# A change to a kernel

A Trainium2 kernel in Tile. Each change is traced through the code before it is run; then its result is given, and at the end why.

## The reference

~~~python
import numpy as np
import jax
import jax.numpy as jnp
def _softmax(x, axis=-1):
    return jax.nn.softmax(x, axis=axis)
def _gelu(x):
    return jax.nn.gelu(x, approximate=True)
def _silu(x):
    return jax.nn.silu(x)
def _sigmoid(x):
    return jax.nn.sigmoid(x)
def _layernorm(x, axis=-1, eps=1e-05):
    m = jnp.mean(x, axis=axis, keepdims=True)
    v = jnp.var(x, axis=axis, keepdims=True)
    return (x - m) / jnp.sqrt(v + eps)
def _scatter_add(tgt, idx, src, axis=0):
    return tgt.at[idx].add(src)
def _segment_sum(src, seg, n):
    return jax.ops.segment_sum(src, seg, n)
kernel_name = 'mk_cond_resid_d1_seqx_r2_4806c4'
def setup_inputs(seed: int=0):
    np.random.seed(seed)
    _w = jnp.asarray
    def _rec_inputs():
        import jax
        import jax.numpy as jnp
        _rk = jax.random.key(seed)
        x = 0.000341 + 1 * jax.random.normal(jax.random.fold_in(_rk, 1), (4, 1024, 512), jnp.float32)
        _lenS = 1024 - jax.random.randint(jax.random.fold_in(_rk, 7), (4,), 0, max(1, 1024 // 4) + 1, jnp.int32)
        _lenS2 = 1024 - jax.random.randint(jax.random.fold_in(_rk, 8), (4,), 0, max(1, 1024 // 4) + 1, jnp.int32)
        cond_512 = -0.003599 + 1.01223 * jax.random.normal(jax.random.fold_in(_rk, 11), (4, 256), jnp.float32)
        return (x, cond_512)
    x, cond_512 = _rec_inputs()
    def _L0_cond_setup():
        import jax, jax.numpy as jnp
        import numpy as np
        B, L, D = (8, 1024, 512)
        key = jax.random.key(seed)
        k0, k1, k2, k3 = jax.random.split(key, 4)
        hidden0 = jax.random.normal(k0, (B, D // 2), dtype=jnp.float32)
        hidden1 = jax.random.normal(k1, (B, D // 2), dtype=jnp.float32)
        x = jax.random.normal(k2, (B, L, D), dtype=jnp.float32)
        W = jax.random.normal(k3, (3 * D, D), dtype=jnp.float32) * (1.0 / np.sqrt(3 * D))
        b = jnp.zeros((D,), dtype=jnp.float32)
        return {'hidden0': hidden0, 'hidden1': hidden1, 'x': x, 'W': W, 'b': b}
    _L0_cond_all = _L0_cond_setup()
    _L0_cond_in = {k: v for k, v in _L0_cond_all.items() if k in ('W', 'b')}
    del _L0_cond_all
    return {'x': x, 'cond_512': cond_512, 'L0_cond_W': _L0_cond_in['W'], 'L0_cond_b': _L0_cond_in['b']}
def reference(x, cond_512, L0_cond_W, L0_cond_b):
    import jax
    import jax.numpy as jnp
    def _L0_cond_ref(hidden0, hidden1, x, W, b):
        import jax, jax.numpy as jnp
        import numpy as np
        B, L, D = (8, 1024, 512)
        hidden = jnp.concatenate([hidden0, hidden1], axis=-1)
        x_mean = jnp.mean(x, axis=1, keepdims=True)
        ones_L = jnp.ones((1, L, 1), dtype=x.dtype)
        fused = jnp.concatenate([x, x_mean * ones_L, hidden[:, None, :] * ones_L], axis=-1)
        relation = jax.nn.relu(jnp.einsum('bld,do->blo', fused, W) + b)
        return relation
    x = x + _L0_cond_ref(cond_512, cond_512, x, L0_cond_W, L0_cond_b)
    return x
_drawn_inputs = setup_inputs
def setup_inputs(seed=0):
    import zlib
    import numpy as np
    out = dict(_drawn_inputs(seed))
    spreads = {'L0_cond_b': (0.0, 0.1)}
    factors = {}
    for name, (base, spread) in spreads.items():
        noise = np.random.default_rng([zlib.crc32(name.encode()), seed]).standard_normal(out[name].shape)
        drawn = base * np.exp(spread * noise) if base else spread * noise
        out[name] = jnp.asarray(drawn.astype(out[name].dtype))
    for name, factor in factors.items():
        out[name] = (out[name] * factor).astype(out[name].dtype)
    return out
~~~

## The kernel

This version passes the check below.

~~~python
from contextlib import ExitStack
import concourse.bass as bass
import concourse.tile as tile
from concourse import mybir
from concourse.masks import make_identity
from concourse._compat import with_exitstack
F32 = mybir.dt.float32
F32R = mybir.dt.float32r
BF16 = mybir.dt.bfloat16
AF = mybir.ActivationFunctionType
ALU = mybir.AluOpType
AX = mybir.AxisListType
PSUM = bass.MemoryType.PSUM
N_WARM = 11
@with_exitstack
def kernel_body(
    ctx: ExitStack,
    tc: tile.TileContext,
    x: bass.AP,
    cond: bass.AP,
    W: bass.AP,
    b: bass.AP,
    out: bass.AP,
):
    nc = tc.nc
    B, L, D = x.shape
    H = cond.shape[1]
    P = 128
    Q = 32
    NQ = P // Q
    J = D // P
    KH = H // P
    T = 512
    NB = T // Q
    GR = L // T
    NG = B * GR
    HT = T // 2
    HB = NB // 2
    NZ = 6
    LEAD = 11
    const = ctx.enter_context(tc.tile_pool(name="const", bufs=1))
    zpool = ctx.enter_context(tc.tile_pool(name="zpool", bufs=NZ))
    spool = ctx.enter_context(tc.tile_pool(name="spool", bufs=J + LEAD))
    small = ctx.enter_context(tc.tile_pool(name="small", bufs=2))
    rpool = ctx.enter_context(tc.tile_pool(name="rpool", bufs=4))
    opool = ctx.enter_context(tc.tile_pool(name="opool", bufs=2))
    ps_o = ctx.enter_context(tc.tile_pool(name="ps_o", bufs=6, space=PSUM))
    ps_x = ctx.enter_context(tc.tile_pool(name="ps_x", bufs=2, space=PSUM))
    ctx.enter_context(tc.manual_schedule())
    xv = x.rearrange("r (g n t) (i d) -> (r g) i t n d", t=Q, n=NB, i=NQ)
    ov = out.rearrange("r (g n t) (i d) -> (r g) i t n d", t=Q, n=NB, i=NQ)
    Wv = W.rearrange("(s i j a) o -> s i a j o", i=NQ, j=J, a=Q)
    def quarter(i):
        return slice(i * Q, (i + 1) * Q)
    ident = const.tile([P, P], F32, name="ident")
    make_identity(nc, ident)
    zs = {}
    def load_x(g, n0=0, n1=NB, engines=(nc.sync,) * 4):
        if g not in zs:
            zs[g] = zpool.tile([P, NB, P], F32, tag="z", name=f"z{g}")
        for i in range(NQ):
            engines[i].dma_start(out=zs[g][quarter(i), n0:n1], in_=xv[g, i, :, n0:n1])
    def load_w(w, s, j0=0, j1=J, engines=(nc.sync,) * 4):
        for i in range(NQ):
            engines[i].dma_start(out=w[quarter(i), j0:j1], in_=Wv[s, i, :, j0:j1])
    both = (nc.sync, nc.sync, nc.scalar, nc.scalar)
    w_x = const.tile([P, J, D], F32, name="w_x")
    w_mean = const.tile([P, J, D], F32, name="w_mean")
    load_x(0, 0, HB, both)
    load_w(w_x, 0, 0, J // 2, both)
    load_w(w_x, 0, J // 2, J)
    c_sb = const.tile([B, H], F32, name="c_sb")
    nc.gpsimd.dma_start(out=c_sb, in_=cond)
    bT = const.tile([P, J], F32, name="bT")
    for i in range(NQ):
        nc.gpsimd.dma_start(
            out=bT[quarter(i)], in_=b.rearrange("(i j a) -> i a j", i=NQ, j=J)[i]
        )
    load_x(0, HB, NB)
    load_x(1)
    load_w(w_mean, 1)
    w_cond = const.tile([P, 2, KH * D], F32, name="w_cond")
    nc.sync.dma_start(
        out=w_cond.rearrange("p s (h o) -> p s h o", h=KH),
        in_=W[2 * D : 3 * D].rearrange("(s h p) o -> p s h o", p=P, h=KH),
    )
    for g in range(2, NZ):
        load_x(g)
    warm = const.tile([P, T], BF16, name="warm")
    nc.vector.memset(warm, 0.0)
    ones = const.tile([P, 1], F32, name="ones")
    nc.vector.memset(ones, 1.0)
    table_warm = const.tile([P, 1], F32, name="table_warm")
    nc.scalar.activation(table_warm, ones, AF.Relu)
    pw = ps_x.tile([P, T], F32, tag="aux", name="pw")
    pt = pw[:, : KH * B].rearrange("p (h b) -> p h b", h=KH)
    cT = const.tile([P, KH, B], F32, name="cT")
    def warm_up(n):
        for _ in range(n):
            nc.tensor.matmul(
                pw[:, KH * B :], lhsT=warm[:, :P], rhs=warm[:, KH * B :], start=True, stop=True
            )
    warm_up(N_WARM - 4)
    for h in range(KH):
        nc.tensor.matmul(
            pt[:, h, :], lhsT=c_sb[:, h * P : (h + 1) * P], rhs=ident[:B, :B],
            start=True, stop=True,
        )
    warm_up(4)
    quarters = const.tile([P, NQ, Q], F32, name="quarters")
    w_hi = const.tile([P, J, D], F32R, name="w_hi")
    w_lo = const.tile([P, J, D], F32R, name="w_lo")
    def given(t):
        return t.rearrange("p (i c a) -> p c i a", i=NQ, c=J)
    def reordered(t):
        return t.rearrange("p (c i a) -> p c i a", c=J, i=NQ)
    def split_w_hi(eng, j):
        out_, in_ = reordered(w_hi[:, j, :]), given(w_x[:, j, :])
        if eng is nc.scalar:
            eng.activation(out_, in_, AF.Copy)
        else:
            eng.tensor_copy(out_, in_)
    def split_w_lo(eng, j):
        eng.tensor_tensor(
            reordered(w_lo[:, j, :]),
            given(w_x[:, j, :]),
            reordered(w_hi[:, j, :].bitcast(F32)),
            ALU.subtract,
        )
    xT, hi, lo, sums = {}, {}, {}, {}
    NS = GR + 1
    def prep_tiles(g):
        r, s = divmod(g, GR)
        if s == 0:
            sums[r] = small.tile([P, J, NS], F32, tag="sums", name=f"sums{r}")
            if r:
                nc.gpsimd.memset(sums[r], 0.0)
        hi[g], lo[g] = [], []
    def turn(g, j, t0=0, t1=T):
        if not t0:
            if g > 1:
                xT[g, j] = ps_x.tile([P, T], F32, tag="aux", name=f"xT{g}_{j}")
            elif not j:
                first = opool.tile([P, J, T], F32, tag="o", name=f"xT{g}")
                for k in range(J):
                    xT[g, k] = first[:, k, :]
            hi[g].append(spool.tile([P, T], F32R, tag="hi", name=f"hi{g}_{j}"))
            lo[g].append(spool.tile([P, T], F32R, tag="lo", name=f"lo{g}_{j}"))
        nc.vector.transpose(
            xT[g, j][:, t0:t1].rearrange("p (n t) -> p n t", t=Q),
            zs[g][:, t0 // Q : t1 // Q, j * Q : (j + 1) * Q],
        )
    def split_hi(g, j, t0=0, t1=T):
        r, s = divmod(g, GR)
        if t0:
            s = NS - 1
        nc.scalar.activation(
            hi[g][j][:, t0:t1], xT[g, j][:, t0:t1], AF.Copy,
            accum_out=sums[r][:, j, s : s + 1],
        )
    def split_lo(g, j, t0=0, t1=T):
        nc.vector.tensor_tensor(
            lo[g][j][:, t0:t1], xT[g, j][:, t0:t1], hi[g][j][:, t0:t1].bitcast(F32),
            ALU.subtract,
        )
    wc = const.tile([P, KH * D], F32, name="wc")
    parts, totals = {}, {}
    def cond_weights(eng):
        eng.tensor_tensor(wc, w_cond[:, 0, :], w_cond[:, 1, :], ALU.add)
    def weigh_cond(r, eng):
        terms = small.tile([P, J + KH, D], F32, tag="terms", bufs=1, name=f"terms{r}")
        for k in range(KH):
            nc.scalar.activation(
                terms[:, J + k, :], wc[:, k * D : (k + 1) * D], AF.Copy,
                scale=cT[:, k, r : r + 1],
            )
        eng.tensor_tensor(terms[:, J, :], terms[:, J, :], terms[:, J + 1, :], ALU.add)
        parts[r] = terms
    def total(r):
        tot = small.tile([P, J], F32, tag="tot", name=f"tot{r}")
        nc.vector.tensor_reduce(tot, sums[r], AX.X, ALU.add)
        nc.vector.tensor_scalar(tot, tot, 1.0 / L, None, ALU.mult)
        totals[r] = tot
    def weigh_mean(r):
        for j in range(J):
            nc.scalar.activation(
                parts[r][:, j, :], w_mean[:, j, :], AF.Copy, scale=totals[r][:, j : j + 1]
            )
    def add_up(r, eng):
        t = parts[r]
        eng.tensor_tensor(t[:, 0:2, :], t[:, 0:2, :], t[:, 2:4, :], ALU.add)
        eng.tensor_tensor(t[:, 0, :], t[:, 0, :], t[:, 1, :], ALU.add)
        eng.tensor_tensor(t[:, 0, :], t[:, 0, :], t[:, J, :], ALU.add)
    def add_partitions(r):
        terms = parts[r]
        turned = terms[:, 1, :]
        nc.vector.transpose(turned, terms[:, 0, :])
        s = small.tile([P, D // Q], F32, tag="s", name=f"s{r}")
        nc.vector.tensor_reduce(s, turned.rearrange("p (k a) -> p k a", a=Q), AX.X, ALU.add)
        parts[r] = s
    biases = {}
    def bias_term(r):
        pb = ps_x.tile([P, NQ, J], F32, tag="aux", name=f"pb{r}")
        nc.tensor.matmul(
            pb.rearrange("p i c -> p (i c)"), lhsT=quarters.rearrange("p i a -> p (i a)"),
            rhs=parts.pop(r), start=True, stop=True,
        )
        t = small.tile([P, J], F32, tag="bias", name=f"bias{r}")
        for i in range(NQ):
            q = quarter(i)
            nc.vector.tensor_tensor(t[q], pb[q, i, :], bT[q], ALU.add)
        biases[r] = t
    def bank(g, c):
        return ps_o.tile([P, T], F32, tag="po", name=f"po{g}_{c}")
    def passes(g):
        return ((w_hi, hi[g]), (w_lo, hi[g]), (w_hi, lo[g]))
    def product(po, g, c, t0=0, t1=T):
        n = 0
        for w, v in passes(g):
            for j in range(J):
                nc.tensor.matmul(
                    po[:, t0:t1], lhsT=w[:, j, c * P : (c + 1) * P], rhs=v[j][:, t0:t1],
                    start=(n == 0), stop=(n == 3 * J - 1),
                )
                n += 1
    def product_in_order(pos, order, t0, t1):
        for n, (w, v, j) in enumerate(order):
            for c in range(J):
                nc.tensor.matmul(
                    pos[c][:, t0:t1], lhsT=w[:, j, c * P : (c + 1) * P], rhs=v[j][:, t0:t1],
                    start=(n == 0), stop=(n == len(order) - 1),
                )
    outs, ys = {}, {}
    def keep(g, c, po):
        y = rpool.tile([P, T], F32, tag="kept", name=f"kept{g}_{c}")
        nc.scalar.activation(y, po, AF.Copy)
        return y
    def relu(g, c, po, t0=0, t1=T):
        y = rpool.tile([P, T], F32, tag="y", name=f"y{g}_{c}_{t0}")
        nc.scalar.activation(
            y[:, t0:t1], po[:, t0:t1], AF.Relu, bias=biases[g // GR][:, c : c + 1]
        )
        ys[g, c, t0] = y
    def turn_back(g, c, t0=0, t1=T):
        if g not in outs:
            outs[g] = opool.tile([P, NB, P], F32, tag="o", name=f"o{g}")
        nc.vector.transpose(
            outs[g][:, t0 // Q : t1 // Q, c * Q : (c + 1) * Q],
            ys.pop((g, c, t0))[:, t0:t1].rearrange("p (n t) -> p n t", t=Q),
        )
    def add_x(eng, g, n0, n1, c=None):
        d = slice(0, P) if c is None else slice(c * Q, (c + 1) * Q)
        o = outs[g][:, n0:n1, d]
        eng.tensor_tensor(o, o, zs[g][:, n0:n1, d], ALU.add)
    def store(g, n0=0, n1=NB, engines=(nc.sync,) * 4):
        for i in range(NQ):
            engines[i].dma_start(out=ov[g, i, :, n0:n1], in_=outs[g][quarter(i), n0:n1])
    prep_tiles(0)
    prep_tiles(1)
    for j in range(J):
        turn(0, j, 0, HT)
        split_hi(0, j, 0, HT)
    split_w_hi(nc.vector, 0)
    split_w_hi(nc.scalar, 1)
    split_lo(0, 0, 0, HT)
    split_lo(0, 1, 0, HT)
    split_w_hi(nc.vector, 3)
    split_w_hi(nc.scalar, 2)
    split_lo(0, 2, 0, HT)
    split_lo(0, 3, 0, HT)
    for j in range(J):
        split_w_lo(nc.vector if j < J // 2 else nc.gpsimd, j)
    for j in range(J):
        turn(0, j, HT, T)
        split_hi(0, j, HT, T)
    for j in range(J):
        split_lo(0, j, HT, T)
    nc.vector.tensor_copy(cT, pt)
    pos = [bank(0, c) for c in range(J)]
    product_in_order(
        pos,
        [(w_hi, hi[0], 0), (w_hi, hi[0], 1), (w_hi, lo[0], 0), (w_hi, lo[0], 1)]
        + [(w_hi, hi[0], 3), (w_hi, hi[0], 2), (w_hi, lo[0], 3), (w_hi, lo[0], 2)]
        + [(w_lo, hi[0], j) for j in range(J)],
        0, HT,
    )
    for j in range(J):
        turn(1, j)
        split_hi(1, j)
    split_lo(1, 0)
    total(0)
    for j in range(1, J):
        split_lo(1, j)
    delta = small.tile([P, Q], F32, tag="delta", bufs=1, name="delta")
    nc.vector.tensor_reduce(
        delta, ident.rearrange("p (i a) -> p a i", i=NQ), AX.X, ALU.add
    )
    nc.vector.tensor_copy(quarters, delta.unsqueeze(1).to_broadcast([P, NQ, Q]))
    product_in_order(pos, [(w, v, j) for w, v in passes(0) for j in range(J)], HT, T)
    cond_weights(nc.vector)
    kept = [keep(0, c, pos[c]) for c in range(J)]
    weigh_cond(0, nc.vector)
    weigh_mean(0)
    add_up(0, nc.vector)
    add_partitions(0)
    waiting = [(0, c, kept[c]) for c in range(J)]
    in_sbuf = {(0, c) for c in range(J)}
    ready, turned = [], []
    todo = [(g, j) for g in range(2, NG) for j in range(J)]
    at = {}
    def split_turned(step):
        while turned:
            g, j = turned.pop(0)
            split_lo(g, j)
            if g % GR == GR - 1:
                r = g // GR
                if j == 0:
                    weigh_cond(r, nc.vector if r == 1 else nc.gpsimd)
                elif j == J - 1:
                    total(r)
                    at.setdefault(step + 1, []).append(lambda r=r: weigh_mean(r))
                    eng, n = (nc.vector, 0) if r == 1 else (nc.gpsimd, 3)
                    at.setdefault(step + 2, []).append(lambda r=r, eng=eng: add_up(r, eng))
                    at.setdefault(step + 2 + n, []).append(lambda r=r: add_partitions(r))
                    at.setdefault(step + 3 + n, []).append(lambda r=r: bias_term(r))
    def turn_back_ready():
        while ready:
            g, c = ready.pop(0)
            turn_back(g, c)
            if c == J - 1:
                add_x(nc.gpsimd, g, 0, HB)
                add_x(nc.gpsimd, g, HB, NB)
                store(g)
                if g + NZ < NG:
                    load_x(g + NZ)
    for g in range(1, NG - 1):
        for c in range(J):
            step = g * J + c
            po = bank(g, c)
            product(po, g, c)
            if step == 2 * J - 1:
                bias_term(0)
            for f in at.pop(step, []):
                f()
            fresh = []
            while waiting and waiting[0][0] // GR in biases and len(fresh) < 2:
                g1, c1, po1 = waiting.pop(0)
                relu(g1, c1, po1)
                fresh.append((g1, c1))
            new = 0
            while todo and new < 2 and todo[0][0] * J + todo[0][1] <= step + LEAD:
                g1, c1 = todo.pop(0)
                if c1 == 0:
                    prep_tiles(g1)
                turn(g1, c1)
                split_hi(g1, c1)
                split_turned(step)
                turned.append((g1, c1))
                new += 1
            if not new:
                split_turned(step)
            turn_back_ready()
            ready += fresh
            held = [n for n, (g1, c1, po1) in enumerate(waiting) if not (g1, c1) in in_sbuf]
            if len(held) > 4:
                g1, c1, po1 = waiting[held[0]]
                waiting[held[0]] = (g1, c1, keep(g1, c1, po1))
                in_sbuf.add((g1, c1))
            waiting.append((g, c, po))
    g = NG - 1
    for t0 in (0, HT):
        n0, n1 = t0 // Q, (t0 + HT) // Q
        for c in range(J):
            po = bank(g, c)
            product(po, g, c, t0, t0 + HT)
            turn_back_ready()
            for f in at.pop(g * J + c, []) if not t0 else []:
                f()
            while waiting:
                g1, c1, po1 = waiting.pop(0)
                relu(g1, c1, po1)
                ready.append((g1, c1))
            relu(g, c, po, t0, t0 + HT)
            turn_back(g, c, t0, t0 + HT)
            add_x(nc.vector if t0 and c == J - 1 else nc.gpsimd, g, n0, n1, c)
        store(g, n0, n1, (nc.sync, nc.sync, nc.sync, nc.gpsimd) if t0 else (nc.sync,) * 4)
_INS = ["x", "cond_512", "L0_cond_W", "L0_cond_b"]
_OUTS = [((4, 1024, 512), "float32")]
def kernel(**inputs):
    import numpy as _np
    import concourse.bacc as _bacc
    import concourse.tile as _tile
    from concourse import mybir as _mybir
    from concourse.bass_utils import run_bass_kernel_spmd as _run
    nc = _bacc.Bacc("TRN2", target_bir_lowering=False, num_devices=1)
    arrays, args = {}, []
    for name in _INS:
        a = _np.ascontiguousarray(inputs[name])
        arrays[f"in_{name}_dram"] = a
        args.append(nc.dram_tensor(f"in_{name}_dram", a.shape, _mybir.dt.from_np(a.dtype), kind="ExternalInput").ap())
    for i, (shape, dtype) in enumerate(_OUTS):
        dt = _mybir.dt.from_np(_np.dtype(dtype))
        args.append(nc.dram_tensor(f"out_{i}_dram", shape, dt, kind="ExternalOutput").ap())
    with _tile.TileContext(nc) as tc:
        kernel_body(tc, *args)
    r = _run(nc, [arrays], core_ids=[0])
    return r.results[0]["out_0_dram"]
~~~

## The check

Each version is built for the chip and then run in the instruction-level simulator with its race detector on. The run must end, and the outputs must be finite and agree with the reference within bounds. A version can fail by a data race, a semaphore race, a deadlock, NaN or inf, wrong values, a read of memory that it has not written, or a refusal by the build. The simulator fills memory that was never written with NaN and refuses most reads of bytes that still belong to an earlier tile. Tile gives a tile its slot at its first write; tiles of one tag take their slots in the order in which the code first writes them, while other ready work may be reordered; a deadlock over slots is found when the kernel is built.

## Change 1, to the kernel above

~~~diff
--- before.py
+++ after.py
@@ -297,17 +297,17 @@
     )
     nc.vector.tensor_copy(quarters, delta.unsqueeze(1).to_broadcast([P, NQ, Q]))
     product_in_order(pos, [(w, v, j) for w, v in passes(0) for j in range(J)], HT, T)
-    cond_weights(nc.vector)
     kept = [keep(0, c, pos[c]) for c in range(J)]
-    weigh_cond(0, nc.vector)
-    weigh_mean(0)
-    add_up(0, nc.vector)
-    add_partitions(0)
     waiting = [(0, c, kept[c]) for c in range(J)]
     in_sbuf = {(0, c) for c in range(J)}
     ready, turned = [], []
     todo = [(g, j) for g in range(2, NG) for j in range(J)]
-    at = {}
+    at = {
+        J: [lambda: cond_weights(nc.gpsimd)],
+        J + 1: [lambda: weigh_cond(0, nc.vector), lambda: weigh_mean(0)],
+        J + 2: [lambda: add_up(0, nc.vector), lambda: add_partitions(0)],
+        J + 3: [lambda: bias_term(0)],
+    }
     def split_turned(step):
         while turned:
             g, j = turned.pop(0)
@@ -338,10 +338,6 @@
             step = g * J + c
             po = bank(g, c)
             product(po, g, c)
-            if step == 2 * J - 1:
-                bias_term(0)
-            for f in at.pop(step, []):
-                f()
             fresh = []
             while waiting and waiting[0][0] // GR in biases and len(fresh) < 2:
                 g1, c1, po1 = waiting.pop(0)
@@ -359,6 +355,8 @@
                 new += 1
             if not new:
                 split_turned(step)
+            for f in at.pop(step, []):
+                f()
             turn_back_ready()
             ready += fresh
             held = [n for n, (g1, c1, po1) in enumerate(waiting) if not (g1, c1) in in_sbuf]
~~~

### Trace

**Step 1. Hunks in order.**
- Hunk 1 removes the pre-loop calls `cond_weights(nc.vector)`, `weigh_cond(0, nc.vector)`, `weigh_mean(0)`, `add_up(0, nc.vector)` and `add_partitions(0)`. It enters them in `at` under steps J=4, 5, 6, and `bias_term(0)` under 7. `cond_weights` moves to `nc.gpsimd`. Touched: `wc`, `terms` (pool `small`, `bufs=1`), tag `s`, `parts`, tag `aux`, `biases`.
- Hunk 2 removes `bias_term(0)` at step 7 and the `at.pop` loop, which both stood just after `product`.
- Hunk 3 puts the `at.pop` loop after the turn and split work of the step and before `turn_back_ready()`.

**Step 2. Constants.** x is (4, 1024, 512), so B=4, D=512, J=4, KH=2, T=512, GR=2, NG=8. The loop runs g=1..6, c=0..3, so `step = g * J + c` goes 4..27. Keys 4, 5, 6 and 7 are each met once, during g=1. Entries with key 28 or more belong to the g=7 tail, which still pops `at.pop(g * J + c, [])`.

**Step 3. Does `cond_weights(nc.gpsimd)` stay legal?** Its operands are `wc` and the two halves of `w_cond`, all float32 const tiles in SBUF. The Trainium skill page on PSUM bars GpSimd from PSUM, and none of these is in PSUM. `w_cond` is filled by the sync DMA before the loop. `wc` is read at step 5 by the Scalar activations in `weigh_cond(0, ...)`, one step after the GpSimd write, and Tile places the wait. The operands hold.

**Step 4. Are names ready when the closures run?** `weigh_cond(0)` sets `parts[0]` at step 5, and `weigh_mean(0)` follows in the same list. `totals[0]` was set by `total(0)` before the loop, and `cT` by `nc.vector.tensor_copy(cT, pt)`. `add_up(0)` reads `parts[0]` at step 6, `add_partitions(0)` replaces it by `s0`, and `bias_term(0)` pops that at step 7. `quarters` is written before the loop. No key is missing, and each byte has a writer traced earlier.

**Step 5. Do the kept slots and output banks still suffice with the bias later?** At step 7 the relu loop now precedes `bias_term(0)`, so nothing is relu'd there.

| step | relus | held before append | keep |
|---|---|---|---|
| 7 | none | 3 | none |
| 8 | (0,0), (0,1) | 4 | none |
| 9 | (0,2), (0,3) | 5 | (1,0) |
| 10 | (1,0), (1,1) | 4 | none |

The keep at step 9 needs a fifth `kept` slot out of 4. `kept0_0` was read by the relu at step 8, earlier on the Scalar queue, so the slot comes free. For `ps_o` (6 banks), `po1_2` needs `pos[0]`, whose `keep` is before the loop. `po2_2` at step 10 needs `po1_0`, read by the keep at step 9. These orders run forward on the queues, so this stretch has no cycle of its own.

**Step 6. The one-slot tag `terms`.** `terms = small.tile([P, J + KH, D], F32, tag="terms", bufs=1, ...)` allows one live tile. `terms0` is first written at step 5 and last read in `add_partitions(0)`; that call is now at step 6. The question is when `terms1` is first written. Only `weigh_cond(1, ...)` does that, from `split_turned` when (3,0) is taken.

Trips of the turn loop, two entries a step. The limit `todo[0][0] * J + todo[0][1] <= step + LEAD` is 15 at step 4, so it does not bind here.
- Step 4: turn (2,0), then turn (2,1); the second call of `split_turned` does `split_lo(2,0)`. `turned` holds (2,1). After that, `cond_weights`.
- Step 5: turn (2,2), `split_lo(2,1)`; turn (2,3), `split_lo(2,2)`. `turned` holds (2,3). After that, `weigh_cond(0)` and `weigh_mean(0)`.
- Step 6: turn (3,0), `split_lo(2,3)`; turn (3,1), then `split_turned(6)` takes (3,0): `split_lo(3,0)`, and as `g % GR == GR - 1` and `j == 0`, `weigh_cond(1, nc.vector)`. Only after this does `for f in at.pop(step, [])` issue `add_up(0, nc.vector)` and `add_partitions(0)`.

So `weigh_cond(1)` is written ahead of the last users of `terms0`.

**Step 7. What waits on what at step 6.**
- Scalar: the activation into `terms1[:, J, :]` is the first write of `terms1`, so it needs the only slot, which belongs to `terms0` until `add_up(0)` and `add_partitions(0)` finish.
- Vector, in written order: `split_lo(3,0)`; then `eng.tensor_tensor(terms[:, J, :], ...)` of `weigh_cond(1)`, which needs both Scalar writes of `terms1`; then the `add_up(0)` adds; then the transpose of `add_partitions(0)`.

The Vector add on `terms1` waits for Scalar, Scalar waits for the release of `terms0`, and that release waits for Vector instructions behind the add. The skill's PSUM page states the VectorE and ScalarE queues are strict FIFO, so a waiting head is not passed. The cycle is closed.

**Step 8. Could a reordering undo the cycle?** `add_up(0)` has its inputs once step 5's activations are done, so a scheduler free to move it ahead of the `terms1` add could escape. But the body enters `ctx.enter_context(tc.manual_schedule())`, which by name fixes the written order; its definition is not printed. Before the change `add_up(0)` and `add_partitions(0)` stood before the loop, ahead of `weigh_cond(1)`, so the same tag had no cycle.

**Step 9. Later batches, briefly.** For r=2 and r=3, `weigh_cond` is called from `split_turned` when (5,0) and (7,0) are taken. With two entries a step, (5,0) is turned at step 10 and split in the same step. The r=1 entries come from (3,3), split at step 8 as the first pair of that step is taken: `weigh_mean(1)` at 9, `add_up(1)` and `add_partitions(1)` at 10. The `at` loop now follows `split_turned` there too, so `weigh_cond(2, nc.gpsimd)` would precede the last reads of `terms1`. That cycle would run through Scalar, since later Scalar work waits on it, but GpSimd holds the add, so Vector could still proceed. It needs no further pursuit, because step 6 of the loop is met first.

**Step 10. Weighing.** The moved arithmetic, operand rules, banks and kept slots hold. The fault is the one-slot `terms` tag: `terms1` demands its slot in front of the Vector instructions that retire `terms0`, with a Vector instruction dependent on `terms1` between them. Under the written order this is certain, and it is a deadlock over slots, which is expected to surface when the kernel is built. The remaining doubt is whether the order is truly kept. The forecast is a deadlock.

Verdict before the run: it deadlocks (chance of passing: 5 in 100).

### Result

The version deadlocked.

~~~text
DeadlockException: Deadlock detected!
Tile terms1_431 (needed by I-432, InstActivation from kernel.py::173) is waiting for a slot of tag 'terms' of pool 'small' (bufs=1); all of that tag's slots are held by terms0_398.
If the tiles on a line above must be live at the same time, raise bufs= for their tag or give some of them another tag.
  line 402, in kernel: with _tile.TileContext(nc) as tc:
~~~

## Trying a fix

Steps 6 and 7 found this: terms1_431 waits for the one slot of tag 'terms' held by terms0_398, as the at.pop loop follows split_turned. That loop must run before the split work, and before the relu loop too, so that bias_term(3) at step 27 lets two relus through.

~~~diff
--- before.py
+++ after.py
@@ -339,4 +339,6 @@
             po = bank(g, c)
             product(po, g, c)
+            for f in at.pop(step, []):
+                f()
             fresh = []
             while waiting and waiting[0][0] // GR in biases and len(fresh) < 2:
@@ -356,6 +358,4 @@
             if not new:
                 split_turned(step)
-            for f in at.pop(step, []):
-                f()
             turn_back_ready()
             ready += fresh
~~~

At steps 6, 10 and 18 the last reads of terms0, terms1 and terms2 now precede the next weigh_cond. Batch 0 stays inside the loop and cond_weights stays on GpSimd. With bias_term(3) ahead of the relus of step 27, only two of group 6 remain for the tail, so its y slots suffice. No tile is added. The remaining risk is an unforeseen wait around the GpSimd write of wc, which looks small. Chance of passing: 93 in 100.

The patched version passed the check.

The run confirms that the printed orders build and pass; the patched version was not run on a chip. The patch cures the slot cycle, and keeps batch 0 inside the loop and `cond_weights` on GpSimd. It gives up the loop's late place in every step. That the loop must also precede the relus is read from the code: no run tested the loop placed between the relus and the turn and split work.

## Why change 1 failed

The deciding rule is the code's one slot (`bufs=1`) plus written order on each engine: what frees an old tile must not stand behind an instruction on its engine that needs the next one. The Trainium skill's PSUM page calls the VectorE queue strict FIFO. Before the change, `add_up(0)` and `add_partitions(0)` stood ahead of the loop, and `at.pop` ran ahead of `split_turned` in each step.

On a chip. The build stops while the instructions are being ordered, so no program exists and nothing reaches a chip.

The trace in hindsight. Step 6 decided it by running the trips to (3,0), and step 7 closed the cycle. The counts for steps 4 to 6 and the bank table of step 5 recompute correctly.

Step 9 is false in "That cycle would run through Scalar": there is no cycle at r=2. `weigh_cond(2, nc.gpsimd)` is written before `add_up(1)` at step 10, but no Vector instruction between them needs `terms2`, so Vector can retire `terms1`, as the step's own next clause half admits. In the patched version `add_up(1)` and `add_partitions(1)` come first at that step.

Step 8 rested on the unprinted `manual_schedule()`; the result settles that no reordering rescued this build.

The trace did not follow the tag `y` into the tail. By the code, with `bias_term(3)` after the relus of step 27, all four tiles of group 6 wait for the tail. The relu of (7,0) then wants a fifth `y` slot of 4, and Vector reaches `turn_back(7, 0)` before the call that frees one. No run showed this.

To carry over. When calls that free a tile are moved later, run the code to the first write of the tile that takes its slot (the next tile of the tag where `bufs=1`) and check whether an engine that must free the old tile first has to execute an instruction that needs the new one, directly or through another engine.
